# A change to a kernel

A Trainium2 kernel in raw Bass. Each change is traced through the code before it is run; then its result is given, and at the end why.

## The inputs

From the reference program:

~~~python
kernel_name = 'mk_macaron_d2_jaxref_r8_d2c130'
~~~

The reference program's inputs, by name, type and shape:

~~~text
L0_attn_x: float32 [8, 512, 128]
L0_attn_W_in: float32 [400, 128]
L0_attn_conv_w: float32 [384, 4]
L0_attn_conv_b: float32 [384]
L0_attn_A_param: float32 [16]
L0_attn_dt_bias: float32 [16]
L0_attn_W_out: float32 [128, 128]
L0_ffn_w_gate: float32 [8, 128]
L0_ffn_W1: float32 [8, 128, 512]
L0_ffn_b1: float32 [8, 512]
L0_ffn_W2: float32 [8, 512, 128]
L0_ffn_b2: float32 [8, 128]
L1_attn_W_q: float32 [128, 128]
L1_attn_W_k: float32 [128, 128]
L1_attn_W_v: float32 [128, 128]
L1_ffn_wqkv: float32 [2, 128, 1536]
L1_ffn_q_scale: float32 [2, 64]
L1_ffn_k_scale: float32 [2, 64]
L1_ffn_wo: float32 [2, 512, 128]
L1_ffn_ln_g: float32 [2, 128]
L1_ffn_ln_b: float32 [2, 128]
L1_ffn_w1: float32 [2, 128, 682]
L1_ffn_b1: float32 [2, 682]
L1_ffn_w2: float32 [2, 341, 128]
L1_ffn_b2: float32 [2, 128]
~~~

## The kernel

This version passes the check below. Parts that the changes do not touch are left out, as marked.

~~~python
import math
from contextlib import ExitStack
import numpy as np
import concourse.bass as bass
from concourse import mybir
F32 = mybir.dt.float32
F32R = mybir.dt.float32r
BF16 = mybir.dt.bfloat16
ALU = mybir.AluOpType
ACT = mybir.ActivationFunctionType
AX = mybir.AxisListType
P = 128
# ... lines 13 to 34 left out
GROUP = 4
# ... lines 36 to 127 left out
    def take(self, eng, n, src, b, after=None):
# ... lines 129 to 164 left out
def moe_phase(nc, m, app, w, route, x_sorted, y_tokens, x_in_hbm, consts):
    XB, UB, GB, YB = 0, [1, 2], [3, 4], [5, 6]
    TURN, SB, CB, BACK = (0, 1, 2, 3, 5, 6), (4, 7), 6, (7, 0)
    ROUND = RING * GROUP
    NR, ODD = NTILE // ROUND, NTILE % ROUND
    ahead = lambda q, upto: q % GROUP == 1 and (upto == ROUND or q // GROUP + 1 < upto // GROUP)
    PART = 2
    SCALED = [(0, 1), (1, NH_SEQ), (NH_SEQ, NB)]
    MOST = NH_SEQ * TT
    AT = MOST * NE
    PAD = MOST // 2
    strides = lambda n: [1 << j for j in range((n - 1).bit_length())]
    first = app == 0
    with Phase(nc) as c:
# ... lines 179 to 203 left out
        chosen, before = sb("chosen", [P, PAD + MOST, NE], BF16), sb("before", [P, 2, PAD + MOST, NE], BF16)
# ... lines 205 to 249 left out
        def _(pe):
# ... lines 251 to 270 left out
            def ranks(i):
# ... lines 272 to 274 left out
                sums = before[:, (len(strides(n)) - 1) % 2, :, :]
# ... lines 276 to 310 left out
            def round_of(i, first=False, upto=ROUND):
                es = held(nc, mybir.EngineType.PE, route.owner, ROUND * i, upto + GROUP, NE - 1)
                for q in range(upto):
                    up(i, q, es[q + GROUP])
                    if ahead(q, upto):
# ... lines 316 to 369 left out
        def _(act):
# ... lines 371 to 406 left out
            if first:
# ... lines 408 to 413 left out
                act.dma_start(m.before[:], consts["before"]).then_inc(rest_in, 16)
# ... lines 415 to 458 left out
            def round_of(i, first=False, upto=ROUND):
                for q in range(upto):
                    if ahead(q, upto):
# ... lines 462 to 482 left out
        def _(dve):
# ... lines 484 to 505 left out
            def select(i):
# ... lines 507 to 524 left out
                for j, s in enumerate(strides(n)):
                    part, last = before[:, j % 2, :, :], part
# ... lines 527 to 571 left out
            def tables():
                flat = lambda t: t[:].rearrange("o h e -> o (h e)")
                tile_no = m.steps[0:1, CAP // P:CAP // P + LATE]
                def sum_to(lo, hi):
                    n = hi - lo
                    step(dve.tensor_tensor(prior[:, lo:hi], m.before[0:1].unsqueeze(1).to_broadcast([1, n, NE, NE]),
# ... lines 578 to 622 left out
            step(dve.memset(before[:, :, :PAD, :], 0.0), False)
# ... lines 624 to 692 left out
            def round_of(i, first=False, upto=ROUND):
                es = held(nc, mybir.EngineType.DVE, route.owner, ROUND * i, upto + GROUP, NE - 1)
                for q in range(upto):
# ... lines 696 to 698 left out
                    if ahead(q, upto):
# ... lines 700 to 1226 left out
def macaron_phase(nc, m, app, ws, route):
    A, K, S, O, V, F, G = 0, 1, 2, 4, 5, 6, 7
    NT = T // P
# ... lines 1230 to 1236 left out
    with Phase(nc) as c:
# ... lines 1238 to 1281 left out
        def _(pe):
            def project(k, j, t, lay, which):
                if not live(k):
                    return
                w = ws[layer(j, lay)]
                cols = slice(t * P, (t + 1) * P)
                x = hh[:, cols], hl[:, cols]
                if which == 2:
                    pe.wait_ge(v_kept, START + k)
                    if t == 2 and there(j - 2):
                        pe.wait_ge(gelued, START + MC * (j - 1))
                    mm3(pe, m.ps[:, V, :], x, (w.h[:, 2, :], w.l[:, 2, :])).then_inc(v_projected, 1)
                    return
                if which == 1 and t % 2 == 0:
                    pe.wait_ge(split, START + 2 * j + t // 2 + 1)
                if isinstance(k, int) and k == 1:
                    pe.wait_ge(rotated, START + 1)
                if live(k - 2):
                    pe.wait_ge((qt_kept, kt_kept)[which], START + k - 1)
                mm3(pe, m.ps[:, A + which, :], x, (w.h[:, which, :], w.l[:, which, :])).then_inc(qk_projected, 1)
# ... lines 1302 to 1335 left out
                        for r in range(H2):
                            rows = slice(DH * r, DH * r + DH)
                            lo = t * P + k * WIN
                            mm = pe.matmul(m.ps[k * WIN:(k + 1) * WIN, S + r, p * P:(p + 1) * P],
                                           qt[rows, p, k * WIN:(k + 1) * WIN], kt[rows, p, lo:lo + 2 * WIN],
                                           start=False, stop=True, skip_group_check=True)
                mm.then_inc(sim_done, 1)
            def turn_probs(n, r):
                if not live(n):
                    return
                pe.wait_ge(shared[r], START + n + 1)
                for p in range(HP):
                    tr = pe.transpose(m.ps[:, S + r, p * P:(p + 1) * P], probs[:, r, p, :], m.ident[:])
                tr.then_inc(pt_done[r], 1)
            def values(k, j, t):
                if not live(k):
                    return
                pe.wait_ge(v_kept, START + k + 1)
                pe.wait_ge(v_copied[t], START + V_MOVES[t] * (j + 1))
                if t % 2:
                    pe.wait_ge(ol_kept, START + k)
                else:
                    pe.wait_ge(u_done, START + 2 * j + t // 2)
                for r in range(H2):
                    pe.wait_ge(pt_kept[r], START + k + 1)
                for p in range(HP):
                    for half in range(2):
                        for r in range(H2):
                            cols = slice(p * P + half * WIN, p * P + (half + 1) * WIN)
                            mm = pe.matmul(m.ps[r * DH:(r + 1) * DH, O, cols], (v_even, v)[half][:, t, H2 * p + r, :],
                                           pts[:, r, cols], start=True, stop=True)
                mm.then_inc(pv_done, 1)
            def output(j, s, lay):
                if not there(j):
                    return
                w = ws[layer(j, lay)]
                pe.wait_ge(ol_kept, START + NT * j + 2 * (s + 1))
                for p in range(HP):
                    mm = mm3(pe, m.ps[:, O, :H2 * P], (w.woh[:, p, :], w.wol[:, p, :]), (oh[:, p, :], ol[:, p, :]),
                             start=(p == 0), stop=(p == HP - 1))
                mm.then_inc(y_done, 1)
            def centre(j):
                if not there(j):
                    return
                pe.wait_ge(f_taken, START + 2 * (j + 1))
                if there(j - 1):
                    pe.wait_ge(gated, START + MC * (j - 1) + 2)
                pe.matmul(m.ps[:, F, :], m.center[:], fs[:], start=True, stop=True).then_inc(f_centred, 1)
            def variance(j):
                if not there(j):
                    return
                pe.wait_ge(f_squared, START + j + 1)
                pe.wait_ge(gated, START + MC * j)
                pe.matmul(m.ps[:, G, :], m.mean_of[:], fq[:], start=True, stop=True).then_inc(f_varied, 1)
            def up(j, lay, part, i, bank, sem_, count):
                if not there(j):
                    return
                w = ws[layer(j, lay)]
                pe.wait_ge(f_split, START + j + 1)
                pe.wait_ge(sem_, START + count)
                cols = slice(part * HID + i * MW, part * HID + i * MW + width[i])
                mm3(pe, m.ps[:width[i], bank, :], (w.w1h[:, cols], w.w1l[:, cols]), (fh[:], fl[:])).then_inc(up_done, 1)
            def down(j, lay):
                if not there(j):
                    return
                w = ws[layer(j, lay)]
                pe.wait_ge(gated, START + MC * (j + 1))
                if there(j + 1):
                    pe.wait_ge(f_logged, START + j + 2)
                for i in range(MC):
                    mm = pe.matmul(m.ps[:, G, :], w.w2[:width[i], i, :], prod[:width[i], i, :], start=(i == 0), stop=(i == MC - 1))
                mm.then_inc(down_done, 1)
            def item(i, lay=None):
                for t in range(NT):
                    n = i * NT + t
                    before = (i, t - 1) if t else (i - 1, NT - 1)
                    ahead = (i + (t + 3) // NT, (t + 3) % NT)
                    sims(n, t)
                    turn_qk(n + 1, (t + 1) % NT)
                    if t == 0:
# ... lines 1416 to 1423 stand in the diff
                        up(i - 1, lay, 0, 0, F, gelued, MC * (i - 1) + 1)
                    project(n + 3, *ahead, lay, 0)
                    project(n + 3, *ahead, lay, 2)
                    turn_probs(n, 1)
                    if t == 1:
                        variance(i - 1)
# ... lines 1430 to 1437 stand in the diff
                        up(i - 1, lay, 1, 2, V, v_kept, min(n + 4, NU) if isinstance(n, int) else n + 4)
            pe.sem_inc(pv_done, PV_BASE - START)
            for i in range(-1, 2):
                item(i)
            with pe.Fori(2, NB - 2) as i:
                item(i, 0)
            for i in range(NB - 2, NB + 2):
                item(i)
            with pe.Fori(NB + 2, NI - 2) as i:
                item(i, 1)
            for i in range(NI - 2, NI + 2):
                item(i)
        @block.scalar
        def _(act):
            def square(k):
                if not live(k):
                    return
                act.wait_ge(qk_projected, START + 2 * k + 2)
                act.wait_ge(ss_done, START + k)
                act.activation(squares[:], m.ps[:, A:A + 2, :], ACT.Square).then_inc(squared, 1)
            def scale(k):
                if not live(k):
                    return
                act.wait_ge(ss_done, START + k + 1)
                act.wait_ge(clipped, START + k)
                act.activation(rn[:], ss[:], ACT.Ln, bias=m.tiny[:, 0:1], scale=SS_SCALE).then_inc(ss_logged, 1)
                act.wait_ge(ss_logged, START + k + 1)
                act.activation(rn[:], rn[:], ACT.Exp, scale=-0.5, bias=m.unscale[:, 1:2]).then_inc(rn_done, 1)
            def keep_v(k, j, t):
                if not live(k):
                    return
                act.wait_ge(v_projected, START + k + 1)
                if live(k - NT):
                    act.wait_ge(pv_done, PV_BASE + k - NT + 1)
                    last, at = (j, t - 3) if t == 3 else (j - 1, t + 1)
                    act.wait_ge(v_copied[at], START + V_MOVES[at] * (last + 1))
                act.activation(v[:, t, :, :].rearrange("q h d -> q (h d)"), m.ps[:, V, :], ACT.Copy).then_inc(v_kept, 1)
            def keep_kt(k, t):
                if not live(k):
                    return
                act.wait_ge(k_turned, START + k + 1)
                if live(k - 3):
                    act.wait_ge(sim_done, START + k - 2)
                act.activation(kt[:, :, WIN + t * P:WIN + (t + 1) * P], m.ps[:, K, :].rearrange("q (p k) -> q p k", k=P),
                               ACT.Copy).then_inc(kt_kept, 1)
            def exps(k, r):
                if not live(k):
                    return
                act.wait_ge(maxed[r], START + k + 1)
                act.wait_ge(recip[r], START + k)
                for p in range(HP):
                    e = act.activation(probs[:, r, p, :], m.ps[:, S + r, p * P:(p + 1) * P], ACT.Exp,
                                       bias=nmax[:, r, p:p + 1], accum_out=psum[:, r, p:p + 1])
                e.then_inc(exped[r], 1)
            def keep_turned(k, r):
                if not live(k):
                    return
                act.wait_ge(pt_done[r], START + k + 1)
                act.wait_ge(pv_done, PV_BASE + k)
                act.activation(pts[:, r, :], m.ps[:, S + r, :], ACT.Copy).then_inc(pt_kept[r], 1)
            def f_square(j):
                if not there(j):
                    return
                act.wait_ge(f_centred, START + j + 1)
                act.wait_ge(f_varied, START + j)
                act.activation(fq[:], m.ps[:, F, :], ACT.Square).then_inc(f_squared, 1)
            def f_log(j):
                if not there(j):
                    return
                act.wait_ge(f_varied, START + j + 1)
                act.wait_ge(f_normed, START + j)
                act.activation(fr[:], m.ps[:, G, :], ACT.Ln, bias=m.eps[:, 0:1]).then_inc(f_logged, 1)
            def f_scale(j):
                if not there(j):
                    return
                act.wait_ge(f_logged, START + j + 1)
                act.activation(fr[:], fr[:], ACT.Exp, scale=-0.5).then_inc(f_scaled, 1)
            def gelu(j, lay, i):
                if not there(j):
                    return
# ... lines 1518 to 1522 left out
            def item(i, lay=None):
                for t in range(NT):
                    n = i * NT + t
                    ahead = (i + (t + 3) // NT, (t + 3) % NT)
# ... lines 1527 to 1537 left out
                    keep_v(n + 3, *ahead)
# ... lines 1539 to 1559 left out
        def _(dve):
# ... lines 1561 to 1587 left out
                    return
                dve.wait_ge(q_turned, START + k + 1)
                dve.wait_ge(sim_done, START + k)
                dve.tensor_copy(qt[:].rearrange("q p k -> q (p k)"), m.ps[:, A, :]).then_inc(qt_kept, 1)
            def maxima(k, r):
                if not live(k):
                    return
                dve.wait_ge(sim_done, START + k + 1)
                dve.tensor_reduce(nmax[:, r, :], m.ps[:, S + r, :].rearrange("q (p k) -> q p k", k=P), AX.X, ALU.max,
                                  negate=True).then_inc(maxed[r], 1)
            def reciprocals(k, r):
                if not live(k):
                    return
                dve.wait_ge(exped[r], START + k + 1)
                dve.wait_ge(shared[r], START + k)
                dve.reciprocal(prec[:, r, :], psum[:, r, :]).then_inc(recip[r], 1)
            def keep_out(k, j, t):
                if not live(k):
                    return
                dve.wait_ge(pv_done, PV_BASE + k + 1)
                if t % 2 == 0:
                    dve.wait_ge(y_done, START + 2 * j + t // 2)
                half = slice(t % 2 * P, (t % 2 + 1) * P)
                dve.tensor_copy(oh[:, :, half], m.ps[:, O, :].rearrange("q (p k) -> q p k", k=P)).then_inc(oh_kept, 1)
                dve.wait_ge(oh_kept, START + k + 1)
                dve.tensor_tensor(ol[:, :, half], m.ps[:, O, :].rearrange("q (p k) -> q p k", k=P), oh[:, :, half],
                                  ALU.subtract).then_inc(ol_kept, 1)
            def add_out(j, s, lay):
                if not there(j):
                    return
                cols = bass.ds(start_of(j, lay) + s * H2 * P, H2 * P)
                dve.wait_ge(y_done, START + 2 * j + s + 1)
                dve.tensor_tensor(m.u[:, cols], m.ps[:, O, :H2 * P], m.u[:, cols], ALU.add).then_inc(u_done, 1)
            def f_upper(j):
                if not there(j):
                    return
                dve.wait_ge(f_scaled, START + j + 1)
                dve.wait_ge(up_done, START + 2 * MC * j)
                dve.tensor_tensor(fh[:], m.ps[:, F, :], fr[:], ALU.mult).then_inc(f_upped, 1)
            def f_norm(j):
                if not there(j):
                    return
                dve.wait_ge(f_scaled, START + j + 1)
                dve.wait_ge(f_split, START + j)
                dve.tensor_tensor(fn[:], m.ps[:, F, :], fr[:], ALU.mult).then_inc(f_normed, 1)
            def product(j, lay, i):
                if not there(j):
                    return
                w = ws[layer(j, lay)]
                dve.wait_ge(up_done, START + 2 * MC * j + MC + i + 1)
                dve.wait_ge(gelued, START + MC * j + i + 1)
                dve.wait_ge(down_done, START + j)
                dve.scalar_tensor_tensor(out=prod[:width[i], i, :], in0=m.ps[:width[i], (F, G, F)[i], :],
                                         scalar=w.bias[:width[i], i:i + 1], in1=gate[:width[i], i, :],
                                         op0=ALU.add, op1=ALU.mult).then_inc(gated, 1)
            def f_add(j, lay):
                if not there(j):
                    return
                l = layer(j, lay)
                cols = bass.ds(start_of(j, lay), T)
                dve.wait_ge(down_done, START + j + 1)
                dve.scalar_tensor_tensor(out=m.u[:, cols], in0=m.ps[:, G, :], scalar=ws[l].b2[:, 0:1], in1=m.u[:, cols],
                                         op0=ALU.add, op1=ALU.add).then_inc(f_added, 1)
                if l == 1:
                    dve.wait_ge(f_added, START + j + 1)
                    dve.scalar_tensor_tensor(out=m.x[:, cols], in0=m.u[:, cols], scalar=0.5, in1=m.x[:, cols],
                                             op0=ALU.mult, op1=ALU.add).then_inc(x_done, 1)
            def item(i, lay=None):
                for t in range(NT):
                    n = i * NT + t
                    before = (i, t - 1) if t else (i - 1, NT - 1)
                    ahead = (i + (t + 3) // NT, (t + 3) % NT)
                    maxima(n, 0)
                    keep_qt(n + 1)
                    norms(n + 2)
                    reciprocals(n, 1)
                    if t == 0:
                        product(i - 2, lay, 2)
                    if t == 1:
                        product(i - 2, lay, 1)
# ... lines 1668 to 1673 stand in the diff
                        f_upper(i - 1)
                        f_add(i - 2, lay)
# ... lines 1676 to 1683 stand in the diff
            for i in range(-1, 2):
                item(i)
            with dve.Fori(2, NB - 2) as i:
                item(i, 0)
            for i in range(NB - 2, NB + 2):
                item(i)
            with dve.Fori(NB + 2, NI - 2) as i:
                item(i, 1)
            for i in range(NI - 2, NI + 2):
                item(i)
        @block.gpsimd
        def _(pool):
            def shifted(dst, sem_, j, lay):
                cols = start_of(j, lay)
                pool.tensor_copy(dst[:P // 2, :], m.u[:P // 2, bass.ds(cols, T)]).then_inc(sem_, 1)
                pool.tensor_copy(dst[P // 2:, 1:], m.u[P // 2:, bass.ds(cols, T - 1)]).then_inc(sem_, 1)
            def take(j, lay):
                if not there(j):
                    return
                pool.wait_ge(split, START + 2 * j)
                if layer(j, lay) == 1:
                    pool.wait_ge(f_added, START + j - NB + 1)
                shifted(hs, taken, j, lay)
                pool.wait_ge(taken, START + 2 * (j + 1))
            def await_upper(j, s):
                if not there(j):
                    return
                pool.wait_ge(taken, START + 2 * (j + 1))
                if there(j - 1):
                    pool.wait_ge(v_projected, START + NT * (j - 1) + 2 * (s + 1))
            def upper(j, s):
                if not there(j):
                    return
                cols = slice(s * H2 * P, (s + 1) * H2 * P)
                pool.tensor_copy(hh[:, cols], hs[:, cols]).then_inc(hi_done, 1)
            def lower(j, s):
                if not there(j):
                    return
                cols = slice(s * H2 * P, (s + 1) * H2 * P)
                pool.wait_ge(hi_done, START + 2 * j + s + 1)
                pool.tensor_tensor(hl[:, cols], hs[:, cols], hh[:, cols], ALU.subtract).then_inc(split, 1)
            def f_lower(j):
                if not there(j):
                    return
                pool.wait_ge(f_upped, START + j + 1)
                pool.wait_ge(f_normed, START + j + 1)
                pool.tensor_tensor(fl[:], fn[:], fh[:], ALU.subtract).then_inc(f_split, 1)
            def f_take(j, lay):
                if not there(j):
                    return
                pool.wait_ge(u_done, START + 2 * (j + 1))
                pool.wait_ge(f_centred, START + j)
                shifted(fs, f_taken, j, lay)
                pool.wait_ge(f_taken, START + 2 * (j + 1))
            def add(k):
                if not live(k):
                    return
                pool.wait_ge(rotated, START + k + 1)
                pool.wait_ge(normed, START + k)
                pool.tensor_tensor(sums[:], turned[:, 0, :, :], turned[:, 1, :, :], ALU.add).then_inc(added, 1)
            def norm(k, t):
                if not live(k):
                    return
                pool.wait_ge(clipped, START + k + 1)
                pool.wait_ge(added, START + k + 1)
                if live(k - 2):
                    pool.wait_ge(q_turned, START + k - 1)
                    pool.wait_ge(k_turned, START + k - 1)
                pool.tensor_tensor(qkn[:, t % 2, :, :].rearrange("q k (h d) -> q k h d", d=DH),
                                   sums[:].rearrange("q k (h d) -> q k h d", d=DH),
                                   rc[:].unsqueeze(3).to_broadcast([P, 2, NHD, DH]), ALU.mult).then_inc(normed, 1)
            def share(k, r):
                if not live(k):
                    return
                pool.wait_ge(recip[r], START + k + 1)
                pool.tensor_tensor(probs[:, r, :, :], probs[:, r, :, :], prec[:, r, :].unsqueeze(2).to_broadcast([P, HP, P]),
                                   ALU.mult).then_inc(shared[r], 1)
            def settle(n):
                if live(n):
                    pool.wait_ge(shared[0], START + n + 1)
# ... lines 1764 to 1928 left out
def constants():
# ... lines 1930 to 1938 left out
    k["before"] = np.tile((e[None, :] < e[:, None]).astype(np.float32), (P, 1, 1))
# ... lines 1940 to 1972 left out
def build(nc, ins, out):
    with ExitStack() as c:
# ... lines 1975 to 1978 left out
        m.eps, m.before = sb("eps", [P, 1]), sb("before", [P, NE, NE])
# ... lines 1980 to 2034 left out
USED = ["L0_attn_x", "L0_ffn_W1", "L0_ffn_W2", "gate_t", "b1_flat", "b2_flat", "before", "base0", "steps", "ids", "order", "low", "ident", "center",
# ... lines 2036 to 2050 left out
~~~

## The check

Each version is built for the chip and then run in the instruction-level simulator with its race detector on. The run must end, and the outputs must be finite and agree with the reference within bounds. A version can fail by a data race, a semaphore race, a deadlock, NaN or inf, wrong values, a read of memory that it has not written, or a refusal by the build. The simulator fills memory that was never written with NaN and refuses most reads of bytes that still belong to an earlier tile.

## Change 1, to the kernel above

~~~diff
--- before.py
+++ after.py
@@ -1416,8 +1416,13 @@
                         up(i - 2, lay, 0, 2, F, gated, MC * (i - 2) + 1)
                     if t == 2:
                         down(i - 2, lay)
-                    values(n - 1, *before)
-                    project(n + 3, *ahead, lay, 1)
+                    if t == 3:
+                        output(i, 0, lay)
+                        project(n + 3, *ahead, lay, 1)
+                        values(n - 1, *before)
+                    else:
+                        values(n - 1, *before)
+                        project(n + 3, *ahead, lay, 1)
                     if t == 1:
                         centre(i - 1)
                     if t == 3:
@@ -1430,8 +1435,8 @@
                     if t == 3:
                         up(i - 1, lay, 0, 1, G, gelued, MC * (i - 1) + 2)
                     turn_probs(n, 0)
-                    if t % 2 == 0:
-                        output(before[0], before[1] // 2, lay)
+                    if t == 0:
+                        output(i - 1, 1, lay)
                     if t == 2:
                         up(i - 1, lay, 1, 0, F, f_normed, i)
                         up(i - 1, lay, 1, 1, G, f_added, i - 1)
@@ -1668,6 +1673,7 @@
                     if t == 2:
                         f_norm(i - 1)
                     if t == 3:
+                        add_out(i, 0, lay)
                         product(i - 1, lay, 0)
                     reciprocals(n, 0)
                     if t == 2:
@@ -1676,8 +1682,8 @@
                     keep_out(n - 1, *before)
                     clip(n + 2)
                     rotate(n + 3, *ahead, lay)
-                    if t % 2 == 0:
-                        add_out(before[0], before[1] // 2, lay)
+                    if t == 0:
+                        add_out(i - 1, 1, lay)
                     maxima(n + 1, 1)
             dve.memset(v_even[:P // 2, 0, :, :], 0.0).then_inc(zeroed, 1)
             dve.memset(kt[:, :, :WIN], 0.0).then_inc(zeroed, 1)
~~~

### Trace

1. Hunks in order.
- PE, t == 3: `output(i, 0, lay)` and `project(n + 3, *ahead, lay, 1)` now precede `values(n - 1, *before)`. This touches bank O (4), bank K (1), `y_done`, `qk_projected`, `pv_done`.
- PE, end of trip: output at t == 0 is now written `output(i - 1, 1, lay)`, and the t == 2 one is gone.
- DVE, t == 3: `add_out(i, 0, lay)` is added before `product(i - 1, lay, 0)`. It reads bank O, updates `m.u` and increments `u_done`.
- DVE, end of trip: only `add_out(i - 1, 1, lay)` remains, at t == 0.

2. Are the calls the same set? Formerly t = 0 gave `before = (i-1, 3)`, so (i-1, 3 // 2 = 1), and t = 2 gave (i, 1), so (i, 0). Now t = 0 issues (i-1, 1) and t = 3 issues (i, 0). For i = 0, t = 0 is skipped by `there(-1)` and t = 3 issues (0, 0). For i = 5 the order is (4, 1), then (5, 0). The last block's second half comes at item NI, t = 0, and (NI, 0) is skipped. Counts of `y_done` and `u_done` stay at two per block, in order. `lay` is passed with the same block index as before, so `layer` and the weights agree.

3. Is `output(i, 0)` fed at its new place? It waits `ol_kept >= START + NT*j + 2`. With i = 5 and NT = 4 (block of T = NT tiles, t up to 3), that is START + 22, which is `keep_out` of tiles 20 and 21. Tile 21 is kept at DVE t = 2 as `keep_out(n - 1, *before)`. Its `pv_done` comes from PE t = 2. Both precede PE's t = 3, so nothing circular appears, and the old place waited on the same count even earlier. Both halves of `oh` and `ol` are complete.

4. Can bank O be overwritten or collide? PE sequence: values(21) at t = 2, output(5,0) at t = 3, values(22) at t = 3. Before output writes O, `ol_kept` 22 says both DVE reads of tile 21 finished. Before values(22) writes O, the even branch waits `u_done >= START + 2*5 + 1`, that is START + 11, reached only by `add_out(5, 0)`. DVE reads O after `y_done` 11. Increments sit on the matmul and on the DVE instruction, and the Trainium skill's PSUM page says engine-attached updates fire on completion. No two engines share O at once. The intervening project writes K only.

Tile 23 waits `ol_kept` 23, and output(5,1) waits 24. Tile 24 waits `u_done` 12. The chain alternates correctly.

5. Are `oh` and `ol` overwritten before output reads them? keep_out(22) writes half 0 behind `dve.wait_ge(y_done, START + 2 * j + t // 2)` = START + 11, and output(5,0) is what raises it. Half 1 is rewritten by keep_out(23), later on DVE and behind values(23). Closed.

6. Can DVE reach `add_out(i, 0)` while PE waits for it in values? This is a new obligation: before it, at t = 3, stand `maxima(n, 0)`, `keep_qt(n + 1)`, `norms(n + 2)` and `reciprocals(n, 1)`. Take n = 23.
- maxima needs sims(23), first in PE's trip.
- keep_qt(24) needs `q_turned` for 24, from `turn_qk(n + 1, ...)`, issued before output.
- reciprocals(23, 1) needs `exped[1]`, which needs `maxed[1]`. `maxima(n + 1, 1)` of the previous trip gives it, and sims(23) is done. It also needs `shared[1]` 23, from earlier work.
- norms(25) consumes a projection made at PE t = 2, but its own waits are in lines left out.

None of the printed waits is met only by values(22). ACT's `keep_v(n + 3)` for tile 26 waits `v_projected` 27, which PE raises after values(22). A square or exps that DVE needs before `add_out(5, 0)`, placed behind keep_v(26) on ACT, would therefore close a loop. Ten lines of the ACT trip stand before keep_v unseen, so no printed line shows such a placement.

7. Does projecting before values close a loop? project(26, (6, 2), 1) waits `kt_kept >= START + 25` and `split >= START + 14`. `keep_kt(24)` waits `k_turned` 25, already issued by turn_qk(24), and `sim_done` 22. Both are ahead on PE. Bank K thus has had its transposed contents copied out, and `live(k - 2)` holds even at the first such trip: n = -1 gives k = 2, with keep_kt(0) following turn_qk(0).

For `split` 14, Pool must do lower(6, 1). `await_upper(6, 1)` waits `v_projected >= 24`, tile 23's projection, issued at PE item 5, t = 0. The hazard would be Pool placing lower(6, 1) behind norm(25). That norm waits `clipped` 26, clip(25) follows keep_out(22) on DVE, and keep_out(22) waits for values(22), now behind the project. Pool's trip order is left out. Pool's inputs for lower itself (`taken`, `v_projected`, `hi_done`) are all available well before, so the printed text shows no cycle but does not exclude this one.

8. Does the `rotated` special wait matter? It applies to k == 1, while the moved projects at t = 3 have k = 2, 6, 10. It is not touched.

9. Does anything that waits on values alone feed the project? keep_v and keep_turned wait `pv_done`. keep_turned(23) also waits `pt_done` from turn_probs(23, ·), after both project and values in either order. keep_turned(22) waits `pv_done` for 22 completed values, that is tile 21, already issued. So `pt_kept` for values(22) is reachable.

10. Is `m.u` safe with the later add? add_out(5, 0) writes the first half-block of block 5 later than before, so Pool's take(5) read is no closer. `f_take(5)` waits `u_done` 12, which needs both halves. f_add of block 3 uses other columns and ran at t = 2. f_add(5) follows down_done for that block, which descends from f_take. RAW on one engine does not arise between add_out and the adjacent `product`: that writes `prod` and reads `gate`, F and bias.

11. Does product, now behind add_out, starve PE? product(4, 0) comes after a wait for output(5,0), which PE issues early in t = 3 and which depends only on DVE t = 2. PE's later `up` calls wait on gelued, which come after values anyway. reciprocals(23, 0) is likewise only delayed, and turn_probs(23, 0) stands after values. No circle.

12. Numerics: `output` accumulates HP products with start at p = 0 and stop at the end, in O. project's accumulation group is in K and values' groups are complete per matmul, so no open group is cut. Operands and shapes are as before.

13. Weighing: data ordering closes everywhere printed. The riskiest new access is values(22) writing bank O just after output's result, closed by `pe.wait_ge(u_done, START + 2 * j + t // 2)` against add_out's increment. The residual danger is a deadlock through the unseen order on Pool or ACT (steps 6 and 7). The printed lines supply no such edge, so the forecast is a pass.

Verdict before the run: it passes the check (chance of passing: 77 in 100).

### Result

The version passed the check. It also gave the right result on a Trainium2 chip.

## Why change 1 passed

A near version deadlocked:

~~~text
DeadlockException: Deadlock detected!
simulate(): machine quiescent with 6 timeline(s) still parked — deadlock:
  Core 0: PE waits for DVE, DVE waits for PE.
  The program has branches, so an instruction said to be still to come may never run.
  Core 0: PE is stuck at I-13793 (EventSemaphore, just before kernel.py:1365): mac0_u_done (Sem182) is 3 and must be >= 4. DVE I-18984 (TensorTensor, kernel.py:1625) would add 1, but comes 2 instructions after I-18981, where DVE is stuck; 17 more instructions would add to it.
[cut]
~~~

From that version to this one:

~~~diff
--- before.py
+++ after.py
@@ -1674,6 +1674,6 @@
                         f_norm(i - 1)
                     if t == 3:
+                        add_out(i, 0, lay)
                         product(i - 1, lay, 0)
-                        add_out(i, 0, lay)
                     reciprocals(n, 0)
                     if t == 2:
~~~

At t == 3 PE now runs `output(i, 0, lay)`, then `values(n - 1, *before)`, whose tile has t = 2. It waits `pe.wait_ge(u_done, START + 2 * j + t // 2)`, that is START + 2i + 1. Only `add_out(i, 0, lay)` supplies that count.

In the same trip `product(i - 1, lay, 0)` waits `up_done` for START + 2 * MC * j + MC + 1. PE issues that `up` (part 0, chunk 0, bank F) only after values. So DVE must run add_out before product, and this version's line order does that. add_out itself needs only output(i, 0), which PE issues before values.

The near version has the two DVE lines swapped. Product waits for the `up` behind values, values waits for add_out, and add_out stands behind product. The message fits: PE parked with `mac0_u_done` at 3, needing 4, and the DVE TensorTensor that would add 1 coming after the point where DVE is stuck. The DVE wait is likely product's `up_done`, since the message does not name it. The rule comes from the code's in-order waits and the message.

The trace in hindsight. The forecast was right. Steps 4 and 6 carry it: values needs add_out, and nothing printed before add_out on DVE needs values. They never say that product does, so the placement that avoids the cycle went unnamed.

Step 11, "PE's later `up` calls wait on gelued", is false for the next trip: at t == 0 `up(i - 2, lay, 0, 2, F, gated, MC * (i - 2) + 1)` waits on `gated`, which product raises; for block 4 the count is START + 13.

Step 6, "Ten lines of the ACT trip stand before keep_v unseen", is false: 1527 to 1537 are 11.

Steps 6 and 7 left ACT and Pool order open, resting on left-out lines. The simulator pass shows no deadlock there; the chip run gave the right result too.

To carry over. When the DVE increment that a PE wait needs is moved later, list what each DVE instruction placed before the supplying increment waits for, and check that none of it is issued by PE behind that wait.
